# A change to a kernel

A Trainium2 kernel in raw Bass. Each change is traced through the code before it is run; then its result is given, and at the end why.

## The inputs

The reference program's inputs, by name, type and shape:

~~~text
L0_attn_x: float32 [4, 512, 128]
L0_attn_Wq: float32 [128, 128]
L0_attn_bq: float32 [128]
L0_attn_Wk: float32 [128, 128]
L0_attn_bk: float32 [128]
L0_attn_Wv: float32 [128, 128]
L0_attn_bv: float32 [128]
L0_ffn_W_enc: float32 [128, 256]
L0_ffn_b_enc: float32 [256]
L0_ffn_W_s2c: float32 [256, 64]
L0_ffn_b_s2c: float32 [64]
L0_ffn_Wr: float32 [64, 8]
L0_ffn_br: float32 [8]
L0_ffn_W1: float32 [8, 64, 128]
L0_ffn_b1: float32 [8, 128]
L0_ffn_W2: float32 [8, 128, 64]
L0_ffn_b2: float32 [8, 64]
L0_ffn_W_c2s: float32 [64, 256]
L0_ffn_b_c2s: float32 [256]
L0_ffn_W_dec: float32 [256, 128]
L0_ffn_b_dec: float32 [128]
L0_ffn_ln_g: float32 [128]
L0_ffn_ln_b: float32 [128]
~~~

## The kernel

This version passes the check below. Parts that the changes do not touch are left out, as marked.

~~~python
from contextlib import ExitStack
import concourse.bass as bass
from concourse import mybir
ALU = mybir.AluOpType
ACT = mybir.ActivationFunctionType
AX_X = mybir.AxisListType.X
F32 = mybir.dt.float32
F32R = mybir.dt.float32r
BF16 = mybir.dt.bfloat16
U32 = mybir.dt.uint32
P = 128
EPS = 1e-5
# ... lines 13 to 18 left out
):
    B, S, D = x.shape
    H = W_enc.shape[1]
    M = W_s2c.shape[1]
# ... lines 23 to 28 stand in the diff
    R_Q, R_K, R_ENC, R_C2S, R_B1 = 0, 1, 2, 2 + HC, 2 + 2 * HC
    R_S2C = R_B1 + E
    ROWS = R_S2C + 1
    x_dram = x.rearrange("b (p t) d -> b p t d", t=T)
    out_dram = out.rearrange("b (p t) d -> b p t d", t=T)
    with ExitStack() as ctx:
        def sb(name, shape, dt=F32):
            return ctx.enter_context(nc.sbuf_tensor(name, shape, dt))
        def psum(name):
            return ctx.enter_context(nc.psum_tensor(name, [P, 512], F32))
        def sem(name):
            return ctx.enter_context(nc.semaphore(name))
        ident = sb("ident", [P, P])
# ... lines 42 to 48 stand in the diff
        bv_all = sb("bv_all", [P, D])
        bias_rows = sb("bias_rows", [ROWS, P])
        bias_cols = sb("bias_cols", [P, ROWS])
        bias_half = sb("bias_half", [P, 2 * HC])
        bq_scaled = sb("bq_scaled", [P, 1])
        w_enc = sb("w_enc", [P, H])
        w_s2c_raw = sb("w_s2c_raw", [P, HC, M])
        w_s2c = sb("w_s2c", [P, HC, 2, M])
# ... lines 57 to 69 left out
        w_c2s_hi = sb("w_c2s_hi", [P, H], F32R)
        w_c2s_lo = sb("w_c2s_lo", [P, H], F32R)
        w_dec_raw = sb("w_dec_raw", [P, HC, D])
        w_dec = sb("w_dec", [P, HC, D])
# ... lines 74 to 81 left out
        x_in = sb("x_in", [P, B, T, D])
        x_mid = sb("x_mid", [P, B, T, D])
        x_out = sb("x_out", [P, B, T, D])
        xn = sb("xn", [P, 2, T, D])
# ... lines 86 to 90 left out
        prob_sum = sb("prob_sum", [P, 2, T])
        probs = sb("probs", [P, 2, T, S])
        probsT = sb("probsT", [P, 2, T, T, P])
        attn = sb("attn", [P, 2, T, D])
        hn = sb("hn", [P, 2, T, D])
        hT = sb("hT", [P, 2, S])
        spikes = sb("spikes", [P, 2, HC, S])
# ... lines 98 to 113 left out
        moe_parts = sb("moe_parts", [P, 2, S], F32R)
        spikes2 = sb("spikes2", [P, 2, HC, S])
        z1 = sb("z1", [P, 2, T, D])
        z = sb("z", [P, 2, T, D])
        zn = sb("zn", [P, 2, T, D])
        LN_X, LN_ATT, LN_MID, LN_DEC, LN_Z = range(5)
        stats = sb("stats", [P, 5, 2, T, 6])
        mean_var = sb("mean_var", [P, 5, 2, T, 2])
# ... lines 122 to 142 stand in the diff
        d_qkv = sem("d_qkv")
        d_rows = sem("d_rows")
# ... lines 145 to 153 left out
        d_out = sem("d_out")
        g_zero = sem("g_zero")
        g_const = sem("g_const")
# ... lines 157 to 169 stand in the diff
        pe_bcont = sem("pe_bcont")
        pe_bdec = sem("pe_bdec")
# ... lines 172 to 177 left out
        pe_o = sem("pe_o")
# ... lines 179 to 188 left out
        a_q = sem("a_q")
        a_k = sem("a_k")
        a_exp = sem("a_exp")
        a_pT = sem("a_pT")
        a_hT = sem("a_hT")
        a_enc = sem("a_enc")
        a_cont = sem("a_cont")
        a_e2 = sem("a_e2")
        a_h = sem("a_h")
        a_c2s = sem("a_c2s")
# ... lines 199 to 204 left out
        v_bdec = sem("v_bdec")
        v_stats = [sem(f"v_stats{n}") for n in range(5)]
        v_mv = [sem(f"v_mv{n}") for n in range(5)]
        v_xn = sem("v_xn")
# ... lines 209 to 214 stand in the diff
        v_logit = sem("v_logit")
        v_top = sem("v_top")
# ... lines 217 to 219 left out
        v_gated = sem("v_gated")
# ... lines 221 to 224 left out
        v_z1 = sem("v_z1")
        v_z = sem("v_z")
        v_zn = sem("v_zn")
        v_out = sem("v_out")
        block = ctx.enter_context(nc.Block())
        @block.sync
        def _(sp):
            def row(vec, n=1):
                return vec.rearrange("(a d) -> a d", a=n)
            sp.dma_start(x_in[:, 0], x_dram[0]).then_inc(d_x[0], 16)
            sp.dma_start(wq[:, :], Wq).then_inc(d_qkv, 16)
            sp.dma_start(bias_rows[R_Q:R_Q + 1, :], row(bq)).then_inc(d_rows, 16)
            sp.dma_start(bias_rows[R_K:R_K + 1, :], row(bk)).then_inc(d_rows, 16)
            sp.dma_start(wk[:, :], Wk).then_inc(d_qkv, 16)
            sp.dma_start(bias_rows[R_ENC:R_ENC + HC, :], row(b_enc, HC)).then_inc(d_rows, 16)
            sp.dma_start(bias_rows[R_C2S:R_C2S + HC, :], row(b_c2s, HC)).then_inc(d_rows, 16)
            sp.dma_start(bias_rows[R_B1:R_B1 + E, :], b1).then_inc(d_rows, 16)
            for half in range(2):
                sp.dma_start(bias_rows[R_S2C:R_S2C + 1, half * M:(half + 1) * M], row(b_s2c)).then_inc(d_rows, 16)
            sp.dma_start(wv[:, :], Wv).then_inc(d_qkv, 16)
            sp.dma_start(bv_all[:, :], bv.partition_broadcast(P)).then_inc(d_qkv, 16)
            sp.dma_start(x_in[:, 1], x_dram[1]).then_inc(d_x[1], 16)
            sp.dma_start(w_s2c_raw[:, :, :], W_s2c.rearrange("(c p) m -> p c m", p=P)).then_inc(d_s2c, 16)
            for half in range(2):
                sp.dma_start(w1_raw[half * M:(half + 1) * M], W1.rearrange("e m h -> m e h")).then_inc(d_w1, 16)
            sp.dma_start(w_enc[:, :], W_enc).then_inc(d_enc, 16)
            sp.dma_start(w_r[:, :], Wr).then_inc(d_router, 16)
            sp.dma_start(br_all[:, :], br.partition_broadcast(P)).then_inc(d_router, 16)
            sp.dma_start(b2_all[:, :], b2.rearrange("e m -> (e m)").partition_broadcast(P)).then_inc(d_b2, 16)
            sp.dma_start(w2[:, :, :], W2.rearrange("e h m -> h e m")).then_inc(d_w2, 16)
            sp.dma_start(w_dec_raw[:, :, :], W_dec.rearrange("(c p) d -> p c d", p=P)).then_inc(d_dec, 16)
            sp.dma_start(b_dec_row[:, :], row(b_dec)).then_inc(d_dec, 16)
            for half in range(2):
                sp.dma_start(w_c2s_raw[half * M:(half + 1) * M], W_c2s).then_inc(d_c2s, 16)
            sp.dma_start(x_in[:, 2], x_dram[2]).then_inc(d_x[2], 16)
            sp.dma_start(g_all[:, :], ln_g.partition_broadcast(P)).then_inc(d_ln, 16)
# ... lines 261 to 269 stand in the diff
            nc.gpsimd.memset(warm[:, :], 0.0).then_inc(g_warm, 1)
            nc.gpsimd.memset(minus_half[:, :], -0.5).then_inc(g_const, 1)
# ... lines 272 to 298 stand in the diff
            nc.gpsimd.memset(b_dec_stack[:, :], 0.0).then_inc(g_zero_rows, 1)
            nc.gpsimd.memset(b2_stack[:, :], 0.0).then_inc(g_zero_rows, 1)
            for e in range(E):
# ... lines 302 to 320 stand in the diff
                act.wait_ge(pe_xnT, b + 1)
                nc.scalar.activation(xnT[:, b % 2], ps_a[:, :], ACT.Identity).then_inc(a_xnT, 1)
            def q_out(b):
                act.wait_ge(pe_q, b + 1)
                nc.scalar.activation(qT[:, b % 2], ps_a[:, :], ACT.Identity, bias=bq_scaled[:, :],
                                     scale=SCALE).then_inc(a_q, 1)
            def k_out(b):
                act.wait_ge(pe_k, b + 1)
                nc.scalar.activation(kT[:, b % 2], ps_a[:, :], ACT.Identity,
                                     bias=bias_cols[:, R_K:R_K + 1]).then_inc(a_k, 1)
            def exps(b, t):
                act.wait_ge(v_max, T * b + t + 1)
                nc.scalar.activation(probs[:, b % 2, t], ps_s[t % 2][:, :], ACT.Exp, bias=neg_max[:, b % 2, t:t + 1],
                                     accum_out=prob_sum[:, b % 2, t:t + 1]).then_inc(a_exp, 1)
            def pT_out(b, t):
                act.wait_ge(pe_pT, T * b + t + 1)
                nc.scalar.activation(probsT[:, b % 2, t], ps_t[:, :].rearrange("p (k q) -> p k q", k=T),
                                     ACT.Identity).then_inc(a_pT, 1)
            def hT_out(b):
                act.wait_ge(pe_hT, b + 1)
# ... lines 341 to 347 stand in the diff
                if b == 0:
                    act.wait_ge(v_bcont, 1)
                nc.scalar.activation(cont[:, b % 2], slot(F_CONT)[:, :], ACT.Identity,
                                     bias=b_cont[:, :]).then_inc(a_cont, 1)
# ... lines 352 to 354 left out
            def relu(b, e):
                act.wait_ge(pe_h, E * b + e + 1)
                if e == 0 and b >= 1:
                    act.wait_ge(pe_y, T * b)
                nc.scalar.activation(hidden[:, e], slot(F_H + e)[:, :], ACT.Relu,
# ... lines 360 to 379 stand in the diff
            act.wait_ge(v_bias2, 3)
            q_out(0)
            xnT_out(1)
            exps(0, 0)
            pT_out(0, 0)
            q_out(1)
            exps(0, 1)
            pT_out(0, 1)
            exps(0, 2)
            k_out(1)
            pT_out(0, 2)
# ... lines 391 to 413 stand in the diff
                    pT_out(n, 1)
                relu(b, 3)
# ... lines 416 to 442 stand in the diff
                pe.wait_ge(v_xn, T * (b + 1))
                if b == 0:
                    pe.wait_ge(g_const, 2)
# ... lines 446 to 452 stand in the diff
            def project_q(b):
# ... lines 454 to 456 left out
                nc.tensor.matmul(ps_a[:, :], wq[:, :], xnT[:, b % 2], start=True, stop=True).then_inc(pe_q, 1)
            def project_k(b):
                if b >= 1:
                    pe.wait_ge(a_q, b + 1)
                nc.tensor.matmul((ps_a if b else ps_s[1])[:, :], wk[:, :], xnT[:, b % 2],
                                 start=True, stop=True).then_inc(pe_k, 1)
            def project_v(b):
                if b >= 1:
                    pe.wait_ge(a_k, b)
                for t in range(T):
                    mm = nc.tensor.matmul((ps_a if b else ps_t)[:, t * P:(t + 1) * P],
                                          xnT[:, b % 2, t * P:(t + 1) * P], wv[:, :], start=True, stop=True)
                mm.then_inc(pe_v, 1)
            def scores(b, t):
                if t == 0 and b == 0:
                    pe.wait_ge(a_q, 1)
                    pe.wait_ge(v_k0, 1)
                elif t == 0:
                    pe.wait_ge(a_k, b)
                if T * b + t >= 2:
                    pe.wait_ge(a_exp, T * b + t - 1)
                nc.tensor.matmul(ps_s[t % 2][:, :], qT[:, b % 2, t * P:(t + 1) * P], kT[:, b % 2],
                                 start=True, stop=True).then_inc(pe_s, 1)
            def turn_probs(b, t):
                pe.wait_ge(a_exp, T * b + t + 1)
                if T * b + t >= 1:
                    pe.wait_ge(a_pT, T * b + t)
                else:
                    pe.wait_ge(v_v, 1)
                for k in range(T):
                    mm = nc.tensor.transpose(ps_t[:, k * P:(k + 1) * P], probs[:, b % 2, t, k * P:(k + 1) * P],
                                             ident[:, :])
                mm.then_inc(pe_pT, 1)
            def attend(b, t):
# ... lines 491 to 507 stand in the diff
            def encode(b, c):
                pe.wait_ge(a_hT, b + 1)
# ... lines 510 to 524 stand in the diff
                mm.then_inc(pe_cont, 1)
            def route(b):
# ... lines 527 to 532 stand in the diff
                mm.then_inc(pe_logit, 1)
            def hidden_units(b, e):
                if e == 0:
# ... lines 536 to 543 stand in the diff
                    pe.wait_ge(a_h, E * b + e - 2)
                nc.tensor.matmul(slot(F_H + e)[:, :], w1_hi[:, e], cont_parts[:, b % 2], start=True, stop=False)
                nc.tensor.matmul(slot(F_H + e)[:, :], w1_lo[:, e], cont_parts[:, b % 2], start=False,
                                 stop=True).then_inc(pe_h, 1)
            def expert_out(b, t):
# ... lines 549 to 552 left out
                if t == T - 1:
                    pe.wait_ge(v_gated, T * b + 1)
                if t < T - 1:
                    pe.wait_ge(a_h, E * b + E - 2 + t)
                y = slot(F_Y + t)
                nc.tensor.matmul(y[:, :], ones_bf[:, :], b2_stack[:, :], start=True, stop=False)
                for e in range(E):
                    if t == 0:
                        pe.wait_ge(a_h, E * b + e + 1)
                    mm = nc.tensor.matmul(y[:, e * M:(e + 1) * M], hidden[:, e, t * P:(t + 1) * P], w2[:, e],
                                          start=False, stop=(e == E - 1))
                mm.then_inc(pe_y, 1)
            def turn_moe(b):
                pe.wait_ge(v_moe2, T * (b + 1))
                for t in range(T):
                    mm = nc.tensor.transpose(slot(F_MT)[:, t * P:(t + 1) * P],
                                             moe[:, b % 2, t].rearrange("p a m -> p (a m)"), ident[:, :])
# ... lines 570 to 580 stand in the diff
                if b == 0:
                    pe.wait_ge(v_bdec, 8)
                for t in range(T):
                    d = slot(F_DEC)[:, t * P:(t + 1) * P]
                    nc.tensor.matmul(d, ones_bf[:, :], b_dec_stack[:, :], start=True, stop=False)
                    for c in range(HC):
                        mm = nc.tensor.matmul(d, spikes2[:, b % 2, c, t * P:(t + 1) * P], w_dec[:, c],
                                              start=False, stop=(c == HC - 1))
                mm.then_inc(pe_dec, 1)
            turn_x(0)
            pe.wait_ge(d_rows, 16 * 7)
            nc.tensor.transpose(ps_o[:, 0:ROWS], bias_rows[:, :], ident[0:ROWS, 0:ROWS]).then_inc(pe_bias, 1)
            project_q(0)
            project_k(0)
            project_v(0)
            turn_x(1)
            scores(0, 0)
            scores(0, 1)
            project_q(1)
            turn_probs(0, 0)
            pe.wait_ge(g_s2c, 2)
            pe.wait_ge(g_const, 4)
            pe.wait_ge(v_bias, 1)
            for c in range(HC):
                mm = nc.tensor.matmul(ps_o[:, 0:1], w_s2c[:, c], ones[:, 0:1], start=(c == 0), stop=(c == HC - 1))
            mm.then_inc(pe_bcont, 1)
            scores(0, 2)
            pe.wait_ge(v_bcont, 1)
            attend(0, 0)
            turn_probs(0, 1)
            scores(0, 3)
            project_k(1)
            attend(0, 1)
            turn_probs(0, 2)
            project_v(1)
            attend(0, 2)
# ... lines 617 to 649 stand in the diff
                    scores(n, 3)
# ... lines 651 to 664 stand in the diff
                expert_out(b, 1)
                if more2:
                    turn_x(m)
                expert_out(b, 2)
                if more2:
                    project_q(m)
# ... lines 671 to 710 stand in the diff
                                        bv_all[:, :].unsqueeze(1).to_broadcast([P, T, D]), ALU.add).then_inc(v_v, 1)
            def row_max(b, t):
# ... lines 713 to 730 stand in the diff
                dve.wait_ge(v_hi, b + 1)
                nc.vector.tensor_tensor(cont_parts[M:P, b % 2], cont[M:P, b % 2],
                                        cont_parts[M:P, b % 2].bitcast(F32), ALU.subtract).then_inc(v_cont, 1)
            def router_top(b):
                i = b % 2
                dve.wait_ge(pe_logit, b + 1)
                nc.vector.tensor_tensor(logits[:, i], slot(F_LOGIT)[:, 0:T * E].rearrange("p (t e) -> p t e", t=T),
                                        br_all[:, :].unsqueeze(1).to_broadcast([P, T, E]), ALU.add).then_inc(v_logit, 1)
                dve.wait_ge(v_logit, b + 1)
                for t in range(T):
                    nc.vector.max(top[:, i, t], logits[:, i, t]).then_inc(v_top, 1)
                for t in range(T):
                    dve.wait_ge(v_top, T * b + t + 1)
                    nc.vector.max_index(top_no[:, i, t], top[:, i, t], logits[:, i, t]).then_inc(v_topno, 1)
                nc.vector.tensor_tensor(top_diff[:, i], top[:, i, :, 1], top[:, i, :, 0], ALU.subtract).then_inc(v_diff, 1)
            def router_gates(b):
# ... lines 747 to 765 left out
                nc.vector.tensor_tensor(gate[:, i], pick1[:, i], pick2[:, i], ALU.add).then_inc(v_gate, 2)
# ... lines 767 to 769 left out
            def combine(b, t):
# ... lines 771 to 775 left out
                nc.vector.tensor_tensor(gated[:, n % 2], slot(F_Y + t)[:, :].rearrange("p (e m) -> p e m", e=E),
                                        gate[:, b % 2, t].unsqueeze(2).to_broadcast([P, E, M]),
                                        ALU.mult).then_inc(v_gated, 1)
                if t >= 1:
                    double(b, t - 1)
                dve.wait_ge(v_gated, n + 1)
                nc.vector.tensor_reduce(moe[:, b % 2, t, 0], gated[:, n % 2].rearrange("p e m -> p m e"), AX_X,
                                        ALU.add).then_inc(v_moe, 1)
                if t == T - 1:
                    double(b, t)
            def split_moe(b):
                dve.wait_ge(pe_moeT, b + 1)
                nc.vector.tensor_copy(moe_parts[:, b % 2], slot(F_MT)[:, :]).then_inc(v_mhi, 1)
                dve.wait_ge(v_mhi, b + 1)
                nc.vector.tensor_tensor(moe_parts[M:P, b % 2], slot(F_MT)[M:P, :],
# ... lines 791 to 818 stand in the diff
            nc.vector.tensor_copy(bias_cols[:, :], ps_o[:, 0:ROWS]).then_inc(v_bias, 1)
            dve.wait_ge(v_bias, 1)
            nc.vector.tensor_scalar(bq_scaled[:, :], bias_cols[:, R_Q:R_Q + 1], SCALE, None, ALU.mult).then_inc(v_bias2, 1)
            nc.vector.tensor_scalar(bias_half[:, 0:HC], bias_cols[:, R_ENC:R_ENC + HC], 0.5, None,
                                    ALU.mult).then_inc(v_bias2, 1)
            nc.vector.tensor_scalar(bias_half[:, HC:2 * HC], bias_cols[:, R_C2S:R_C2S + HC], 0.5, None,
                                    ALU.mult).then_inc(v_bias2, 1)
# ... lines 826 to 828 left out
            nc.vector.tensor_scalar(kT[:, 0], ps_s[1][:, :], bias_cols[:, R_K:R_K + 1], None, ALU.add).then_inc(v_k0, 1)
            add_bv(0)
            row_max(0, 0)
            row_max(0, 1)
            dve.wait_ge(pe_bcont, 1)
            nc.vector.tensor_tensor(b_cont[:, :], ps_o[:, 0:1], bias_cols[:, R_S2C:R_S2C + 1], ALU.add).then_inc(
                v_bcont, 1)
            row_max(0, 2)
            dve.wait_ge(d_w1, 32)
            nc.vector.tensor_copy(w1_hi[:, :, :], w1_raw[:, :, :]).then_inc(v_w1, 1)
            row_max(0, 3)
            dve.wait_ge(v_w1, 1)
# ... lines 841 to 848 stand in the diff
                nc.vector.tensor_tensor(rest, row, hi, ALU.subtract).then_inc(s, 1)
                dve.wait_ge(s, base + 2)
                nc.vector.tensor_copy(mid, rest).then_inc(s, 1)
                dve.wait_ge(s, base + 3)
# ... lines 853 to 860 stand in the diff
            dve.wait_ge(g_zero_rows, 2)
# ... lines 862 to 867 stand in the diff
                if b == 1:
# ... lines 869 to 884 stand in the diff
                    nc.vector.tensor_copy(w_c2s_hi[:, :], w_c2s_raw[:, :]).then_inc(v_c2s, 1)
# ... lines 886 to 916 stand in the diff
        "L0_ffn_ln_g", "L0_ffn_ln_b"]
# ... lines 918 to 933 left out
~~~

## The check

Each version is built for the chip and then run in the instruction-level simulator with its race detector on. The run must end, and the outputs must be finite and agree with the reference within bounds. A version can fail by a data race, a semaphore race, a deadlock, NaN or inf, wrong values, a read of memory that it has not written, or a refusal by the build. The simulator fills memory that was never written with NaN and refuses most reads of bytes that still belong to an earlier tile. The race detector takes semaphore waits and drains, with what follows from them, as order. Queue order serves between TensorE's matmuls and transposes, except in the row-tile case below; on another engine it does not order a compute instruction's write after an earlier compute instruction's read, whatever the distance. It also counts as data races, when nothing orders them, two engines on one PSUM bank and 32-partition quadrant, reads included; two matmuls from different row tiles of one tiling mode into one bank and quadrant; and two Pool instructions in which different Q7 cores both read or both write the same 16 partitions, the cores being counted from each operand's start partition. A wait on an engine's compute instruction covers its earlier compute instructions. Most reads of SBUF or PSUM bytes last written under another tensor's name are refused, padding included.

## Change 1, to the kernel above

~~~diff
--- before.py
+++ after.py
@@ -23,6 +23,7 @@
     E = Wr.shape[1]
     EH = W1.shape[2]
     T = S // P
+    TH = T // 2
     HC = H // P
     assert D == P and EH == P and M == 64 and E == 8 and T * D == 512 and E * M == 512
     SCALE = float(D) ** -0.5
@@ -42,7 +43,7 @@
         ones = sb("ones", [P, P])
         ones_bf = sb("ones_bf", [P, P], BF16)
         expert_no = sb("expert_no", [P, E])
-        minus_half = sb("minus_half", [P, T])
+        minus_half = sb("minus_half", [P, TH])
         wq = sb("wq", [P, D])
         wk = sb("wk", [P, D])
         wv = sb("wv", [P, D])
@@ -122,21 +123,15 @@
         eps_term = sb("eps_term", [P, 2, T])
         var_eps = sb("var_eps", [P, 5, 2, T])
         rstd = sb("rstd", [P, 5, 2, T])
-        neg_mean = sb("neg_mean", [P, 5, 2, T])
-        shift = sb("shift", [P, 5, 2, T])
         warm = sb("warm", [P, 1])
         ps_s = [psum("ps_s0"), psum("ps_s1")]
         ps_t = psum("ps_t")
         ps_a = psum("ps_a")
         ps_o = psum("ps_o")
         ring = [psum("ps_f0"), psum("ps_f1"), psum("ps_f2")]
-        F_ENC, F_CONT, F_LOGIT, F_H = 0, HC, 1 + HC, 2 + HC
+        F_HT, F_ENC, F_MT, F_C2S, F_CONT, F_DEC, F_LOGIT, F_H = 0, (1, 3), 2, (4, 5), 6, 7, 8, 9
         F_Y = F_H + E
-        F_MT = F_Y + T
-        F_HT = F_MT + 1
-        F_C2S = F_HT + 1
-        F_DEC = F_C2S + HC
-        assert (F_DEC + 1) % 3 == 0
+        assert (F_Y + T) % 3 == 0
         def slot(product):
             return ring[product % 3]
         d_x = [sem(f"d_x{b}") for b in range(B)]
@@ -157,13 +152,9 @@
         g_s2c = sem("g_s2c")
         g_dec = sem("g_dec")
         g_zero_rows = sem("g_zero_rows")
-        g_eps = [sem(f"g_eps{n}") for n in range(5)]
-        g_shift = [sem(f"g_shift{n}") for n in range(5)]
         g_warm = sem("g_warm")
-        v_negm = [sem(f"v_negm{n}") for n in range(5)]
+        v_veps = [sem(f"v_veps{n}") for n in range(5)]
         v_k0 = sem("v_k0")
-        a_attn = sem("a_attn")
-        a_hn = sem("a_hn")
         a_warm = sem("a_warm")
         g_rstd = [sem(f"g_rstd{n}") for n in range(5)]
         pe_bias = sem("pe_bias")
@@ -209,6 +200,8 @@
         v_v = sem("v_v")
         v_max = sem("v_max")
         v_epst = sem("v_epst")
+        v_attn = sem("v_attn")
+        v_hn = sem("v_hn")
         v_mid = sem("v_mid")
         v_hi = sem("v_hi")
         v_cont = sem("v_cont")
@@ -261,9 +254,11 @@
             sp.dma_start(b_all[:, :], ln_b.partition_broadcast(P)).then_inc(d_ln, 16)
             sp.dma_start(x_in[:, 3], x_dram[3]).then_inc(d_x[3], 16)
             for b in range(B):
-                sp.wait_ge(v_out, b + 1)
-                sp.dma_start(out_dram[b], x_out[:, b]).then_inc(d_out, 16)
-            sp.wait_ge(d_out, 16 * B)
+                for h in range(2):
+                    part = slice(TH * h, TH * (h + 1))
+                    sp.wait_ge(v_out, 2 * b + h + 1)
+                    sp.dma_start(out_dram[b, :, part], x_out[:, b, part]).then_inc(d_out, 16)
+            sp.wait_ge(d_out, 16 * 2 * B)
         @block.gpsimd
         def _(pool):
             nc.gpsimd.memset(ident[:, :], 0.0).then_inc(g_zero, 1)
@@ -272,27 +267,17 @@
             pool.wait_ge(g_zero, 1)
             nc.gpsimd.affine_select(out=ident[:, :], in_=ident[:, :], compare_op=ALU.not_equal, fill=1.0, base=0,
                                     pattern=[[-1, P]], channel_multiplier=1).then_inc(g_const, 1)
-            def inverse_std(n, b):
-                i = b % 2
-                pool.wait_ge(v_mv[n], T * (b + 1))
-                variance = mean_var[:, n, i, :, 1]
-                if n == LN_ATT:
-                    pool.wait_ge(v_epst, b + 1)
-                    nc.gpsimd.tensor_tensor(var_eps[:, n, i], variance, eps_term[:, i], ALU.add).then_inc(g_eps[n], 1)
-                else:
-                    nc.gpsimd.tensor_scalar(var_eps[:, n, i], variance, EPS, None, ALU.add).then_inc(g_eps[n], 1)
-                pool.wait_ge(g_eps[n], b + 1)
-                nc.gpsimd.tensor_tensor(rstd[:, n, i], var_eps[:, n, i], minus_half[:, :], ALU.pow).then_inc(
-                    g_rstd[n], 1)
-                if n in (LN_ATT, LN_MID):
-                    pool.wait_ge(g_rstd[n], b + 1)
-                    pool.wait_ge(v_negm[n], b + 1)
-                    nc.gpsimd.tensor_tensor(shift[:, n, i], neg_mean[:, n, i], rstd[:, n, i], ALU.mult).then_inc(
-                        g_shift[n], 1)
-            inverse_std(LN_X, 0)
+            def inverse_std(n, b, h):
+                part = (slice(None), n, b % 2, slice(TH * h, TH * (h + 1)))
+                pool.wait_ge(v_veps[n], 2 * b + h + 1)
+                nc.gpsimd.tensor_tensor(rstd[part], var_eps[part], minus_half[:, :], ALU.pow).then_inc(g_rstd[n], 1)
+            pool.wait_ge(g_const, 2)
+            for h in range(2):
+                inverse_std(LN_X, 0, h)
             nc.gpsimd.memset(ones[:, :], 1.0).then_inc(g_const, 1)
             nc.gpsimd.memset(ones_bf[:, :], 1.0).then_inc(g_const, 1)
-            inverse_std(LN_X, 1)
+            for h in range(2):
+                inverse_std(LN_X, 1, h)
             pool.wait_ge(d_s2c, 16)
             for half in range(2):
                 nc.gpsimd.tensor_scalar(w_s2c[:, :, half], w_s2c_raw[:, :, :], 0.5, None, ALU.mult).then_inc(g_s2c, 1)
@@ -302,19 +287,18 @@
                 nc.gpsimd.memset(expert_no[:, e:e + 1], float(e)).then_inc(g_const, 1)
             pool.wait_ge(d_dec, 32)
             nc.gpsimd.tensor_scalar(w_dec[:, :, :], w_dec_raw[:, :, :], 0.5, None, ALU.mult).then_inc(g_dec, 1)
-            inverse_std(LN_ATT, 0)
-            inverse_std(LN_MID, 0)
-            for b in range(B):
-                if b >= 1:
-                    inverse_std(LN_DEC, b - 1)
-                    inverse_std(LN_Z, b - 1)
-                if b + 2 < B:
-                    inverse_std(LN_X, b + 2)
-                if b + 1 < B:
-                    inverse_std(LN_ATT, b + 1)
-                    inverse_std(LN_MID, b + 1)
-            inverse_std(LN_DEC, B - 1)
-            inverse_std(LN_Z, B - 1)
+            for n in (LN_ATT, LN_MID):
+                for h in range(2):
+                    inverse_std(n, 0, h)
+            for b in range(B + 1):
+                for n in (LN_DEC, LN_Z):
+                    for h in range(2 if b >= 1 else 0):
+                        inverse_std(n, b - 1, h)
+                for h in range(2 if b + 2 < B else 0):
+                    inverse_std(LN_X, b + 2, h)
+                for h in range(2 if b + 1 < B else 0):
+                    inverse_std(LN_ATT, b + 1, h)
+                    inverse_std(LN_MID, b + 1, h)
         @block.scalar
         def _(act):
             def xnT_out(b):
@@ -341,7 +325,7 @@
                 nc.scalar.activation(hT[:, b % 2], slot(F_HT)[:, :], ACT.Identity).then_inc(a_hT, 1)
             def encode(b, c):
                 act.wait_ge(pe_enc, HC * b + c + 1)
-                nc.scalar.activation(spikes[:, b % 2, c], slot(F_ENC + c)[:, :], ACT.Tanh,
+                nc.scalar.activation(spikes[:, b % 2, c], slot(F_ENC[c])[:, :], ACT.Tanh,
                                      bias=bias_half[:, c:c + 1], scale=0.5).then_inc(a_enc, 1)
             def cont_out(b):
                 act.wait_ge(pe_cont, b + 1)
@@ -360,20 +344,8 @@
                                      bias=bias_cols[:, R_B1 + e:R_B1 + e + 1]).then_inc(a_h, 1)
             def spike(b, c):
                 act.wait_ge(pe_c2s, HC * b + c + 1)
-                nc.scalar.activation(spikes2[:, b % 2, c], slot(F_C2S + c)[:, :], ACT.Tanh,
+                nc.scalar.activation(spikes2[:, b % 2, c], slot(F_C2S[c])[:, :], ACT.Tanh,
                                      bias=bias_half[:, HC + c:HC + c + 1], scale=0.5).then_inc(a_c2s, 1)
-            def attn_norm(b):
-                act.wait_ge(g_shift[LN_ATT], b + 1)
-                for t in range(T):
-                    nc.scalar.activation(attn[:, b % 2, t], ps_o[:, t * P:(t + 1) * P], ACT.Identity,
-                                         bias=shift[:, LN_ATT, b % 2, t:t + 1],
-                                         scale=rstd[:, LN_ATT, b % 2, t:t + 1]).then_inc(a_attn, 1)
-            def mid_norm(b):
-                act.wait_ge(g_shift[LN_MID], b + 1)
-                for t in range(T):
-                    nc.scalar.activation(hn[:, b % 2, t], x_mid[:, b, t], ACT.Identity,
-                                         bias=shift[:, LN_MID, b % 2, t:t + 1],
-                                         scale=rstd[:, LN_MID, b % 2, t:t + 1]).then_inc(a_hn, 1)
             act.wait_ge(g_warm, 1)
             nc.scalar.activation(warm[:, :], warm[:, :], ACT.Exp).then_inc(a_warm, 1)
             xnT_out(0)
@@ -391,23 +363,20 @@
             exps(0, 3)
             pT_out(0, 3)
             exps(1, 0)
-            attn_norm(0)
-            mid_norm(0)
+            exps(1, 1)
             hT_out(0)
+            for c in range(HC):
+                encode(0, c)
+            cont_out(0)
             for b in range(B):
                 n, m = b + 1, b + 2
                 more, more2 = n < B, m < B
-                encode(b, 0)
-                encode(b, 1)
-                if more:
-                    exps(n, 1)
-                cont_out(b)
+                relu(b, 0)
                 if more:
                     pT_out(n, 0)
-                relu(b, 0)
+                relu(b, 1)
                 if more:
                     exps(n, 2)
-                relu(b, 1)
                 relu(b, 2)
                 second_exp(b)
                 if more:
@@ -416,27 +385,29 @@
                 if more:
                     exps(n, 3)
                 relu(b, 4)
+                if more:
+                    pT_out(n, 2)
                 relu(b, 5)
-                if more:
-                    pT_out(n, 2)
                 relu(b, 6)
+                if more:
+                    pT_out(n, 3)
                 relu(b, 7)
-                if more:
-                    pT_out(n, 3)
                 if more2:
                     xnT_out(m)
-                if more:
-                    attn_norm(n)
-                if more2:
                     q_out(m)
                     k_out(m)
                 if more:
-                    mid_norm(n)
                     hT_out(n)
+                    for c in range(HC):
+                        encode(n, c)
+                if more2:
+                    exps(m, 0)
                 for c in range(HC):
                     spike(b, c)
-                if more2:
-                    exps(m, 0)
+                if more:
+                    cont_out(n)
+                if more2:
+                    exps(m, 1)
         @block.tensor
         def _(pe):
             def turn_x(b):
@@ -446,7 +417,7 @@
                 elif b == 1:
                     pe.wait_ge(a_q, 1)
                 else:
-                    pe.wait_ge(v_v, b)
+                    pe.wait_ge(v_attn, T * (b - 1) + TH)
                 for t in range(T):
                     mm = nc.tensor.transpose(ps_a[:, t * P:(t + 1) * P], xn[:, b % 2, t], ident[:, :])
                 mm.then_inc(pe_xnT, 1)
@@ -491,17 +462,19 @@
                 pe.wait_ge(a_pT, T * b + t + 1)
                 if t == 0:
                     pe.wait_ge(v_v, b + 1)
-                    if b >= 1:
-                        pe.wait_ge(a_attn, T * b)
+                if t == 0 and b == 0:
+                    pe.wait_ge(a_q, 2)
+                if t == TH and b >= 1:
+                    pe.wait_ge(v_attn, T * b)
                 for k in range(T):
-                    mm = nc.tensor.matmul(ps_o[:, t * P:(t + 1) * P], probsT[:, b % 2, t, k], v[:, b % 2, k],
+                    mm = nc.tensor.matmul((ps_o if t >= TH or b == 0 else ps_a)[:, t * P:(t + 1) * P], probsT[:, b % 2, t, k], v[:, b % 2, k],
                                           start=(k == 0), stop=(k == T - 1))
-                if t == T - 1:
+                if t % TH == TH - 1:
                     mm.then_inc(pe_o, 1)
             def turn_h(b):
-                pe.wait_ge(a_hn, T * (b + 1))
+                pe.wait_ge(v_hn, T * (b + 1))
                 if b >= 1:
-                    pe.wait_ge(v_gated, T * b)
+                    pe.wait_ge(v_gated, T * b - 2)
                 for t in range(T):
                     mm = nc.tensor.transpose(slot(F_HT)[:, t * P:(t + 1) * P], hn[:, b % 2, t], ident[:, :])
                 mm.then_inc(pe_hT, 1)
@@ -510,15 +483,13 @@
                 if b == 0:
                     pe.wait_ge(d_enc, 16)
                 else:
-                    pe.wait_ge(a_c2s, HC * b - 1 + c)
-                nc.tensor.matmul(slot(F_ENC + c)[:, :], w_enc[:, c * P:(c + 1) * P], hT[:, b % 2],
+                    pe.wait_ge(v_gated, T * b - 1)
+                nc.tensor.matmul(slot(F_ENC[c])[:, :], w_enc[:, c * P:(c + 1) * P], hT[:, b % 2],
                                  start=True, stop=True).then_inc(pe_enc, 1)
             def to_cont(b):
                 pe.wait_ge(a_enc, HC * (b + 1))
                 if b == 0:
                     pe.wait_ge(g_s2c, 2)
-                else:
-                    pe.wait_ge(v_z1, T * b)
                 for c in range(HC):
                     mm = nc.tensor.matmul(slot(F_CONT)[:, :], w_s2c[:, c], spikes[:, b % 2, c],
                                           start=(c == 0), stop=(c == HC - 1))
@@ -527,6 +498,8 @@
                 pe.wait_ge(a_cont, b + 1)
                 if b == 0:
                     pe.wait_ge(d_router, 32)
+                else:
+                    pe.wait_ge(a_c2s, HC * b)
                 for t in range(T):
                     mm = nc.tensor.matmul(slot(F_LOGIT)[:, t * E:(t + 1) * E], cont[0:M, b % 2, t * P:(t + 1) * P],
                                           w_r[:, :], start=True, stop=True)
@@ -536,8 +509,8 @@
                     pe.wait_ge(v_cont, b + 1)
                     if b == 0:
                         pe.wait_ge(v_w1, 2)
-                if e == 1:
-                    pe.wait_ge(a_cont, b + 1)
+                if e == 1 and b >= 1:
+                    pe.wait_ge(v_z1, T * b)
                 if e == 2:
                     pe.wait_ge(v_logit, b + 1)
                 if e >= 3:
@@ -570,11 +543,13 @@
                 mm.then_inc(pe_moeT, 1)
             def to_spikes(b, c):
                 pe.wait_ge(v_mparts, b + 1)
+                if b + 1 < B:
+                    pe.wait_ge(a_enc, HC * (b + 1) + 1)
                 if b == 0:
                     pe.wait_ge(v_c2s, 2)
-                nc.tensor.matmul(slot(F_C2S + c)[:, :], w_c2s_hi[:, c * P:(c + 1) * P], moe_parts[:, b % 2],
+                nc.tensor.matmul(slot(F_C2S[c])[:, :], w_c2s_hi[:, c * P:(c + 1) * P], moe_parts[:, b % 2],
                                  start=True, stop=False)
-                nc.tensor.matmul(slot(F_C2S + c)[:, :], w_c2s_lo[:, c * P:(c + 1) * P], moe_parts[:, b % 2],
+                nc.tensor.matmul(slot(F_C2S[c])[:, :], w_c2s_lo[:, c * P:(c + 1) * P], moe_parts[:, b % 2],
                                  start=False, stop=True).then_inc(pe_c2s, 1)
             def decode(b):
                 pe.wait_ge(a_c2s, HC * (b + 1))
@@ -617,33 +592,30 @@
             turn_probs(0, 3)
             attend(0, 3)
             scores(1, 0)
+            scores(1, 1)
             pe.wait_ge(g_dec, 1)
             pe.wait_ge(a_pT, T)
             for c in range(HC):
                 nc.tensor.matmul(ps_t[:, 0:D], ones[:, :], w_dec[:, c], start=(c == 0), stop=False)
             nc.tensor.matmul(ps_t[:, 0:D], ones[0:1, :], b_dec_row[:, :], start=False, stop=True).then_inc(pe_bdec, 1)
             turn_h(0)
+            for c in range(HC):
+                encode(0, c)
+            to_cont(0)
+            route(0)
+            pe.wait_ge(v_bdec, 2)
             for b in range(B):
                 n, m = b + 1, b + 2
                 more, more2 = n < B, m < B
-                encode(b, 0)
-                encode(b, 1)
-                if more:
-                    scores(n, 1)
-                to_cont(b)
-                if b == 0:
-                    pe.wait_ge(v_bdec, 2)
+                hidden_units(b, 0)
                 if more:
                     turn_probs(n, 0)
-                route(b)
+                hidden_units(b, 1)
                 if more:
                     scores(n, 2)
-                hidden_units(b, 0)
-                hidden_units(b, 1)
+                hidden_units(b, 2)
                 if more:
                     attend(n, 0)
-                hidden_units(b, 2)
-                if more:
                     turn_probs(n, 1)
                 hidden_units(b, 3)
                 if more:
@@ -651,14 +623,13 @@
                 hidden_units(b, 4)
                 if more:
                     attend(n, 1)
+                    turn_probs(n, 2)
                 hidden_units(b, 5)
-                if more:
-                    turn_probs(n, 2)
                 hidden_units(b, 6)
-                hidden_units(b, 7)
                 if more:
                     attend(n, 2)
                     turn_probs(n, 3)
+                hidden_units(b, 7)
                 expert_out(b, 0)
                 if more:
                     attend(n, 3)
@@ -671,40 +642,59 @@
                 expert_out(b, 3)
                 if more2:
                     project_k(m)
+                if more:
+                    turn_h(n)
+                if more2:
+                    project_v(m)
+                if more:
+                    encode(n, 0)
                 turn_moe(b)
-                if more2:
-                    project_v(m)
-                if more:
-                    turn_h(n)
+                if more:
+                    encode(n, 1)
+                if more2:
+                    scores(m, 0)
                 for c in range(HC):
                     to_spikes(b, c)
-                if more2:
-                    scores(m, 0)
+                if more:
+                    to_cont(n)
                 decode(b)
+                if more:
+                    route(n)
+                if more2:
+                    scores(m, 1)
         @block.vector
         def _(dve):
-            def statistics(n, b, source):
-                for t in range(T):
+            def statistics(n, b, h, source):
+                tiles = range(TH * h, TH * (h + 1))
+                part = slice(TH * h, TH * (h + 1))
+                for t in tiles:
                     nc.vector.bn_stats(stats[:, n, b % 2, t], source(t)).then_inc(v_stats[n], 1)
-                for t in range(T):
+                for t in tiles:
                     dve.wait_ge(v_stats[n], T * b + t + 1)
                     nc.vector.bn_aggr(mean_var[:, n, b % 2, t], stats[:, n, b % 2, t]).then_inc(v_mv[n], 1)
-                if n in (LN_ATT, LN_MID):
-                    dve.wait_ge(v_mv[n], T * (b + 1))
-                    nc.vector.tensor_scalar(neg_mean[:, n, b % 2], mean_var[:, n, b % 2, :, 0], -1.0, None,
-                                            ALU.mult).then_inc(v_negm[n], 1)
+                dve.wait_ge(v_mv[n], T * b + TH * (h + 1))
+                if n == LN_ATT:
+                    nc.vector.tensor_tensor(var_eps[:, n, b % 2, part], mean_var[:, n, b % 2, part, 1],
+                                            eps_term[:, b % 2, part], ALU.add).then_inc(v_veps[n], 1)
+                else:
+                    nc.vector.tensor_scalar(var_eps[:, n, b % 2, part], mean_var[:, n, b % 2, part, 1], EPS, None,
+                                            ALU.add).then_inc(v_veps[n], 1)
+            def normed(n, b, h, source, result, done):
+                dve.wait_ge(g_rstd[n], 2 * b + h + 1)
+                for t in range(TH * h, TH * (h + 1)):
+                    nc.vector.tensor_scalar(result(t), source(t), mean(n, b, t), inv(n, b, t), ALU.subtract,
+                                            ALU.mult).then_inc(done, 1)
             def mean(n, b, t):
                 return mean_var[:, n, b % 2, t, 0:1]
             def inv(n, b, t):
                 return rstd[:, n, b % 2, t:t + 1]
             def x_stats(b):
                 dve.wait_ge(d_x[b], 16)
-                statistics(LN_X, b, lambda t: x_in[:, b, t])
+                for h in range(2):
+                    statistics(LN_X, b, h, lambda t: x_in[:, b, t])
             def x_norm(b):
-                dve.wait_ge(g_rstd[LN_X], b + 1)
-                for t in range(T):
-                    nc.vector.tensor_scalar(xn[:, b % 2, t], x_in[:, b, t], mean(LN_X, b, t), inv(LN_X, b, t),
-                                            ALU.subtract, ALU.mult).then_inc(v_xn, 1)
+                for h in range(2):
+                    normed(LN_X, b, h, lambda t: x_in[:, b, t], lambda t: xn[:, b % 2, t], v_xn)
             def add_bv(b):
                 dve.wait_ge(pe_v, b + 1)
                 nc.vector.tensor_tensor(v[:, b % 2], (ps_a if b else ps_t)[:, :].rearrange("p (t d) -> p t d", t=T),
@@ -713,18 +703,26 @@
                 dve.wait_ge(pe_s, T * b + t + 1)
                 nc.vector.tensor_reduce(neg_max[:, b % 2, t:t + 1], ps_s[t % 2][:, :], AX_X, ALU.max,
                                         negate=True).then_inc(v_max, 1)
-            def attn_stats(b):
-                dve.wait_ge(a_exp, T * (b + 1))
-                nc.vector.scalar_tensor_tensor(eps_term[:, b % 2], prob_sum[:, b % 2], EPS, prob_sum[:, b % 2],
-                                               ALU.mult, ALU.mult).then_inc(v_epst, 1)
-                dve.wait_ge(pe_o, b + 1)
-                statistics(LN_ATT, b, lambda t: ps_o[:, t * P:(t + 1) * P])
-            def add_attn(b):
-                dve.wait_ge(a_attn, T * (b + 1))
-                nc.vector.tensor_tensor(x_mid[:, b], attn[:, b % 2], x_in[:, b], ALU.add).then_inc(v_mid, 1)
-            def mid_stats(b):
-                dve.wait_ge(v_mid, b + 1)
-                statistics(LN_MID, b, lambda t: x_mid[:, b, t])
+            def attn_out(b, t):
+                return (ps_o if t >= TH or b == 0 else ps_a)[:, t * P:(t + 1) * P]
+            def attn_stats(b, h):
+                dve.wait_ge(a_exp, T * b + TH * (h + 1))
+                part = slice(TH * h, TH * (h + 1))
+                nc.vector.scalar_tensor_tensor(eps_term[:, b % 2, part], prob_sum[:, b % 2, part], EPS,
+                                               prob_sum[:, b % 2, part], ALU.mult, ALU.mult).then_inc(v_epst, 1)
+                dve.wait_ge(v_epst, 2 * b + h + 1)
+                dve.wait_ge(pe_o, 2 if b == 0 else 2 * b + h + 1)
+                statistics(LN_ATT, b, h, lambda t: attn_out(b, t))
+            def mid_stats(b, h):
+                normed(LN_ATT, b, h, lambda t: attn_out(b, t), lambda t: attn[:, b % 2, t], v_attn)
+                dve.wait_ge(v_attn, T * b + TH * (h + 1))
+                part = slice(TH * h, TH * (h + 1))
+                nc.vector.tensor_tensor(x_mid[:, b, part], attn[:, b % 2, part], x_in[:, b, part],
+                                        ALU.add).then_inc(v_mid, 1)
+                dve.wait_ge(v_mid, 2 * b + h + 1)
+                statistics(LN_MID, b, h, lambda t: x_mid[:, b, t])
+            def mid_norm(b, h):
+                normed(LN_MID, b, h, lambda t: x_mid[:, b, t], lambda t: hn[:, b % 2, t], v_hn)
             def split_cont(b):
                 dve.wait_ge(a_cont, b + 1)
                 nc.vector.tensor_copy(cont_parts[:, b % 2], cont[:, b % 2]).then_inc(v_hi, 1)
@@ -791,28 +789,26 @@
                                         moe_parts[M:P, b % 2].bitcast(F32), ALU.subtract).then_inc(v_mparts, 1)
             def dec_stats(b):
                 dve.wait_ge(pe_dec, b + 1)
-                statistics(LN_DEC, b, lambda t: slot(F_DEC)[:, t * P:(t + 1) * P])
-                dve.wait_ge(v_mv[LN_DEC], T * (b + 1))
+                for h in range(2):
+                    statistics(LN_DEC, b, h, lambda t: slot(F_DEC)[:, t * P:(t + 1) * P])
                 for t in range(T):
                     nc.vector.scalar_tensor_tensor(z1[:, b % 2, t], slot(F_DEC)[:, t * P:(t + 1) * P],
                                                    mean(LN_DEC, b, t), g_all[:, :], ALU.subtract,
                                                    ALU.mult).then_inc(v_z1, 1)
-            def dec_norm(b):
-                dve.wait_ge(g_rstd[LN_DEC], b + 1)
-                for t in range(T):
+            def z_stats(b, h):
+                dve.wait_ge(g_rstd[LN_DEC], 2 * b + h + 1)
+                for t in range(TH * h, TH * (h + 1)):
                     dve.wait_ge(v_z1, T * b + t + 1)
                     nc.vector.scalar_tensor_tensor(z[:, b % 2, t], z1[:, b % 2, t], inv(LN_DEC, b, t), b_all[:, :],
                                                    ALU.mult, ALU.add).then_inc(v_z, 1)
-            def z_stats(b):
-                dve.wait_ge(v_z, T * (b + 1))
-                statistics(LN_Z, b, lambda t: z[:, b % 2, t])
-            def z_norm(b):
-                dve.wait_ge(g_rstd[LN_Z], b + 1)
-                for t in range(T):
-                    nc.vector.tensor_scalar(zn[:, b % 2, t], z[:, b % 2, t], mean(LN_Z, b, t), inv(LN_Z, b, t),
-                                            ALU.subtract, ALU.mult).then_inc(v_zn, 1)
-                dve.wait_ge(v_zn, T * (b + 1))
-                nc.vector.tensor_tensor(x_out[:, b], zn[:, b % 2], x_mid[:, b], ALU.add).then_inc(v_out, 1)
+                dve.wait_ge(v_z, T * b + TH * (h + 1))
+                statistics(LN_Z, b, h, lambda t: z[:, b % 2, t])
+            def z_norm(b, h):
+                normed(LN_Z, b, h, lambda t: z[:, b % 2, t], lambda t: zn[:, b % 2, t], v_zn)
+                dve.wait_ge(v_zn, T * b + TH * (h + 1))
+                part = slice(TH * h, TH * (h + 1))
+                nc.vector.tensor_tensor(x_out[:, b, part], zn[:, b % 2, part], x_mid[:, b, part],
+                                        ALU.add).then_inc(v_out, 1)
             x_stats(0)
             x_norm(0)
             dve.wait_ge(pe_bias, 1)
@@ -841,8 +837,14 @@
             nc.vector.tensor_tensor(w1_lo[:, :, :], w1_raw[:, :, :], w1_hi[:, :, :].bitcast(F32),
                                     ALU.subtract).then_inc(v_w1, 1)
             add_bv(1)
-            attn_stats(0)
+            attn_stats(0, 0)
+            attn_stats(0, 1)
             row_max(1, 0)
+            mid_stats(0, 0)
+            mid_stats(0, 1)
+            row_max(1, 1)
+            mid_norm(0, 0)
+            mid_norm(0, 1)
             def split_row(row, rest, hi, mid, stack, s, base):
                 nc.vector.tensor_copy(hi, row).then_inc(s, 1)
                 dve.wait_ge(s, base + 1)
@@ -853,8 +855,6 @@
                 nc.vector.tensor_copy(stack[0:1], hi[0:1]).then_inc(s, 1)
                 nc.vector.tensor_copy(stack[32:33], mid[32:33]).then_inc(s, 1)
                 nc.vector.tensor_tensor(stack[64:65], rest[64:65], mid[64:65], ALU.subtract).then_inc(s, 1)
-            add_attn(0)
-            mid_stats(0)
             dve.wait_ge(pe_bdec, 1)
             nc.vector.tensor_copy(b_dec_sum[:, :], ps_t[:, 0:D]).then_inc(v_bdec, 2)
             dve.wait_ge(d_b2, 16)
@@ -862,6 +862,7 @@
             split_row(b2_all[:, :], b2_rest[:, :], b2_hi[:, :], b2_mid[:, :], b2_stack[:, :], v_b2, 0)
             dve.wait_ge(v_bdec, 2)
             split_row(b_dec_sum[:, :], b_dec_rest[:, :], b_dec_hi[:, :], b_dec_mid[:, :], b_dec_stack[:, :], v_bdec, 2)
+            split_cont(0)
             for b in range(B):
                 n, m = b + 1, b + 2
                 more, more2 = n < B, m < B
@@ -869,16 +870,9 @@
                     dve.wait_ge(d_ln, 32)
                 if b >= 1:
                     dec_stats(b - 1)
-                if more:
+                router_top(b)
+                if b >= 1 and more:
                     row_max(n, 1)
-                if b >= 1:
-                    dec_norm(b - 1)
-                split_cont(b)
-                if more:
-                    row_max(n, 2)
-                router_top(b)
-                if b >= 1:
-                    z_stats(b - 1)
                 if b == 0:
                     dve.wait_ge(d_c2s, 32)
                     dve.wait_ge(g_const, 12)
@@ -886,31 +880,46 @@
                     dve.wait_ge(v_c2s, 1)
                     nc.vector.tensor_tensor(w_c2s_lo[:, :], w_c2s_raw[:, :], w_c2s_hi[:, :].bitcast(F32),
                                             ALU.subtract).then_inc(v_c2s, 1)
+                for h in range(2 if b >= 1 else 0):
+                    z_stats(b - 1, h)
+                if more:
+                    row_max(n, 2)
+                for h in range(2 if b >= 1 else 0):
+                    z_norm(b - 1, h)
                 router_gates(b)
                 if more:
                     row_max(n, 3)
-                if b >= 1:
-                    z_norm(b - 1)
                 if more2:
                     x_stats(m)
+                if more:
+                    attn_stats(n, 0)
+                if more2:
                     x_norm(m)
+                if more:
+                    mid_stats(n, 0)
                 combine(b, 0)
                 if more:
-                    attn_stats(n)
+                    attn_stats(n, 1)
+                    mid_norm(n, 0)
                 combine(b, 1)
                 if more:
-                    add_attn(n)
-                    mid_stats(n)
+                    mid_stats(n, 1)
                 combine(b, 2)
+                if more:
+                    mid_norm(n, 1)
                 combine(b, 3)
+                if more2:
+                    add_bv(m)
                 split_moe(b)
                 if more2:
-                    add_bv(m)
                     row_max(m, 0)
+                if more:
+                    split_cont(n)
             dec_stats(B - 1)
-            dec_norm(B - 1)
-            z_stats(B - 1)
-            z_norm(B - 1)
+            for h in range(2):
+                z_stats(B - 1, h)
+            for h in range(2):
+                z_norm(B - 1, h)
 _INS = ["L0_attn_x", "L0_attn_Wq", "L0_attn_bq", "L0_attn_Wk", "L0_attn_bk", "L0_attn_Wv", "L0_attn_bv",
         "L0_ffn_W_enc", "L0_ffn_b_enc", "L0_ffn_W_s2c", "L0_ffn_b_s2c", "L0_ffn_Wr", "L0_ffn_br", "L0_ffn_W1",
         "L0_ffn_b1", "L0_ffn_W2", "L0_ffn_b2", "L0_ffn_W_c2s", "L0_ffn_b_c2s", "L0_ffn_W_dec", "L0_ffn_b_dec",
~~~

### Trace

1. The diff in order.
- `TH = 2`; `minus_half` becomes [P, 2]; `neg_mean` and `shift` go.
- Ring products are renumbered: F_HT 0, F_ENC (1,3), F_MT 2, F_C2S (4,5), F_CONT 6, F_DEC 7, F_LOGIT 8, F_H 9..16, F_Y 17..20.
- `g_eps`, `g_shift`, `v_negm`, `a_attn`, `a_hn` go; `v_veps`, `v_attn`, `v_hn` come.
- Sync stores halves of `x_out`, counted on `v_out` and `d_out`.
- Pool keeps only the `ALU.pow`, per half.
- ACT loses both norms and is reordered.
- PE: `attend` writes `ps_a` for t < 2 when b >= 1; ring waits change; the order changes.
- DVE: statistics, norms and adds go by halves and are reordered.

2. Ring slots, product % 3. HT 0, ENC 1 and 0, MT 2, C2S 1 and 2, CONT 0, DEC 1, LOGIT 2, H 0,1,2,0,1,2,0,1, Y 2,0,1,2. The assert holds: 21 % 3 = 0. PE order at the end of trip b, with n = b+1: Y0..Y3, HT(n), ENC0(n), MT(b), ENC1(n), C2S0, C2S1, CONT(n), DEC(b), LOGIT(n), H0(n). The slots run 2,0,1,2,0,1,2,0,1,2,0,1,2,0, so each product displaces the one three earlier.

3. Is each displaced reader finished? With b = 0, n = 1:
- HT(1) displaces Y1: `v_gated` >= T*1-2 = 2, which is combine(0,1).
- ENC0(1) displaces Y2: `v_gated` >= 3.
- MT(0) displaces Y3: `v_moe2` >= 4 follows the last gated product.
- ENC1(1) displaces HT(1): `a_hT` >= 2.
- C2S0 displaces ENC0(1): `a_enc` >= 3.
- C2S1 displaces MT: `v_mparts` >= 1, the last reader.
- CONT(1) displaces ENC1: `a_enc` >= 4.
- DEC(0) displaces C2S0: `a_c2s` >= 2.
- LOGIT(1) displaces C2S1: `a_c2s` >= HC*1 = 2.
- H0(1) displaces CONT: `v_cont` >= 2, and split_cont waited on `a_cont`.
- H1(1) displaces DEC: `v_z1` >= 4, after the bn_stats reads on the same engine.
- H2 displaces LOGIT: `v_logit`.
- H3 onward: `a_h` >= 8b+e-2. Y0, Y1, Y2 displace H5, H6, H7 under `a_h` >= 8b+6, +7, +8; Y3 displaces Y0 under `v_gated` >= 4b+1.
For b = 0, H1 displaces ENC0(0), and to_cont(0) already waited for `a_enc` 2. On the last trip `b + 1 < B` skips the `a_enc` wait; C2S0 then displaces Y2, covered by `v_mparts`. No bank of the ring is written under a reader.

4. `ps_a` now holds attention tiles. Sequence for batch 1: turn_x, q, k, v, attend(1,0), attend(1,1), then turn_x(2). attend(1,0) waits `v_v` >= 2, so add_bv(1) has read the bank. DVE reads it after `pe_o` >= 2*1+0+1 = 3: two increments from batch 0 and one from attend(1,1). attend(1,2) goes to `ps_o`, so no bank is shared during those reads. turn_x(2) waits `v_attn` >= 4*1+2 = 6, the last `ps_a` norm. For batch 3 it is 10. `ps_o`: attend(1,2) waits `v_attn` >= 4, all of batch 0. In batch 0 everything is in `ps_o`, and both DVE halves wait for `pe_o` 2. The `start=True` of tile 1 clears written-bits over the bank, not data, as the Trainium skill's PSUM page says, and tile 0's group is already complete.

5. `ps_t` and the decoder bias: `pe.wait_ge(v_bdec, 2)` now stands before the loop, and turn_probs(1,0) comes after it. The copy of `ps_t` gives that 2 in one increment. Covered.

6. Pool. The variance waits left with the old code; do data still arrive ordered? DVE waits `v_mv` before writing `var_eps`, then increments `v_veps`; Pool waits 2b+h+1. `pool.wait_ge(g_const, 2)` covers `minus_half`. Overwriting `rstd` two batches later: Pool's `v_veps` wait covers the earlier DVE reads. Overwriting `var_eps`: the `g_rstd` wait in `normed` or `z_stats` covers Pool's read. Slices are [P, 2] on both inputs, a legal SBUF operand for Pool.

7. DVE against itself, where queue order does not protect. `eps_term`: `v_epst` >= 2b+h+1 before its read, and its reader is behind `g_rstd`. `attn`: `v_attn` wait, then `v_mid`. `z`: `v_z` wait. `zn`: `v_zn` wait; its reader, the `x_out` add, increments only `v_out`, which DVE never waits on. Is the batch 2 write of `zn` loose? DVE later waits `v_stats`, from instructions after that add, and a wait covers earlier ones. Closed. `mean_var[LN_MID]` and `hn` are followed by `v_hn`, turn_h and a DVE wait on `pe_logit`. `prob_sum` of batch 2 is written by exps(2,0), behind row_max(2,0), which follows attn_stats(0,*).

8. Cross-engine reuse: `cont[n % 2]` is overwritten by cont_out(n); ACT has waited on `pe_h` of batch n-2, and PE there waited for `v_cont`. `cont_parts` is rewritten after DVE waited for `pe_y` of the older batch.

9. Deadlock, prologue. DVE attn_stats(0,*) wants `a_exp` 4 and `pe_o` 2; PE reaches attend(0,3) without needing them. The new `a_q` 2 wait needs project_q(1), issued earlier. scores(1,1) needs `a_exp` 4; row_max(1,1) precedes mid_norm(0), and ACT runs exps(1,1) before hT_out(0). split_cont(0) needs cont_out(0), placed before relu(0,0).

10. Trip b = 0. ACT relu0, pT(1,0), relu1, exps(1,2): scores(1,2) needs `a_exp` 5, done. relu2, second_exp, then router_gates and row_max(1,3) proceed. Line 414 gives pT(1,1), line 415 relu3; then exps(1,3), relu4, pT(1,2), relu5, relu6, pT(1,3), relu7 match PE's H4, turn 2, H5, H6, turn 3, H7. DVE reaches mid_stats(1,0) before combine(0,0); it needs only attend(1,1). combine(0,2) needs expert_out(0,2), behind turn_x(2), whose `v_attn` 6 is already given. turn_h(1) needs `v_hn` 8, issued before combine(0,3). add_bv(2) precedes split_moe, and project_v(2) precedes turn_moe. exps(2,0) stands before spike(0,0); row_max(2,0) needs scores(2,0), issued before to_spikes.

11. Trips b = 1 and last. exps(2,1) waits for row_max(2,1), after dec_stats(0) and router_top(1); both need decode(0) and route(1), whose ACT partners, spike and cont_out(1), come before exps(2,1). Pool order in trip 1, DEC0, Z0, X3, ATT/MID(2,h0), ATT/MID(2,h1), equals DVE's. With B = 4, Pool's b = 4 serves DEC and Z of batch 3. Row maxima cover 1..3 in each trip, 0 at the end. `d_out` ends at 16*2*4 = 128.

12. Left-out lines (`double`, `second_exp`, the head of `combine`) cannot be checked; no printed line shows them relying on a removed semaphore. The riskiest new access is attention output in `ps_a` overwritten by turn_x(b), closed by `pe.wait_ge(v_attn, T * (b - 1) + TH)`. No fault remains; the forecast is a pass.

Verdict before the run: it passes the check (chance of passing: 86 in 100).

### Result

The version passed the check.

## Why change 1 passed

A near version failed with a data race:

~~~text
RaceCondition: Single-core race (core 0)
READ(minus_half) without proper synchronization with prior op WRITE(minus_half) which is Pool instruction #7, but this READ is only synchronized with Pool instructions through #5.
Prior Instruction I-102 :  PL Memset out=[dt.float32@minus_half_set:[[2, 128], [1, 2]]] mode=Const constant=3204448256  update:S[g_const]++1
Current Instruction I-108 :  PL TensorTensor wait:S[v_veps0]>=1 out=[dt.float32@rstd_set:[[40, 128], [1, 2]]] in=[dt.float32@var_eps_set:[[40, 128], [1, 2]], dt.float32@minus_half_set:[[2, 128], [1, 2]]] op=AluOpType.pow  update:S[g_rstd0]++1
~~~

From that version to this one:

~~~diff
--- before.py
+++ after.py
@@ -272,4 +272,5 @@
                 pool.wait_ge(v_veps[n], 2 * b + h + 1)
                 nc.gpsimd.tensor_tensor(rstd[part], var_eps[part], minus_half[:, :], ALU.pow).then_inc(g_rstd[n], 1)
+            pool.wait_ge(g_const, 2)
             for h in range(2):
                 inverse_std(LN_X, 0, h)
@@ -287,16 +288,16 @@
             pool.wait_ge(d_dec, 32)
             nc.gpsimd.tensor_scalar(w_dec[:, :, :], w_dec_raw[:, :, :], 0.5, None, ALU.mult).then_inc(g_dec, 1)
+            for n in (LN_ATT, LN_MID):
+                for h in range(2):
+                    inverse_std(n, 0, h)
             for b in range(B + 1):
-                for h in range(2 if b >= 1 else 0):
-                    inverse_std(LN_DEC, b - 1, h)
-                for h in range(2 if b >= 1 else 0):
-                    inverse_std(LN_Z, b - 1, h)
-                for h in range(2 if 2 <= b + 1 < B else 0):
-                    inverse_std(LN_X, b + 1, h)
-                if b < B:
-                    inverse_std(LN_ATT, b, 0)
-                    inverse_std(LN_MID, b, 0)
-                    inverse_std(LN_ATT, b, 1)
-                    inverse_std(LN_MID, b, 1)
+                for n in (LN_DEC, LN_Z):
+                    for h in range(2 if b >= 1 else 0):
+                        inverse_std(n, b - 1, h)
+                for h in range(2 if b + 2 < B else 0):
+                    inverse_std(LN_X, b + 2, h)
+                for h in range(2 if b + 1 < B else 0):
+                    inverse_std(LN_ATT, b + 1, h)
+                    inverse_std(LN_MID, b + 1, h)
         @block.scalar
         def _(act):
@@ -378,7 +379,7 @@
                     exps(n, 2)
                 relu(b, 2)
+                second_exp(b)
                 if more:
                     pT_out(n, 1)
-                second_exp(b)
                 relu(b, 3)
                 if more:
@@ -882,9 +883,9 @@
                 for h in range(2 if b >= 1 else 0):
                     z_stats(b - 1, h)
-                router_gates(b)
                 if more:
                     row_max(n, 2)
                 for h in range(2 if b >= 1 else 0):
                     z_norm(b - 1, h)
+                router_gates(b)
                 if more:
                     row_max(n, 3)
~~~

The rule comes from the check's text: outside TensorE's matmuls and transposes, the race detector takes only semaphore waits and drains, with what follows from them, as order, and a wait on an engine's compute instruction covers its earlier compute instructions. Pool writes `minus_half` with a memset that increments `g_const`, and `inverse_std` reads it on Pool.

In the old kernel `pool.wait_ge(g_eps[n], b + 1)` stood before each `ALU.pow`. `g_eps` came from a later Pool instruction, so that wait also covered the memset. The change moves the variance add to DVE and removes it. The remaining wait, `v_veps[n]`, follows DVE work and does not cover that memset.

The near version shows the result. I-108, the `pow`, waits only for `S[v_veps0]>=1` and is ordered with Pool through #5, while I-102, the memset of `minus_half`, is #7. Order through #5 likely comes from `pool.wait_ge(g_zero, 1)`.

The differing line that bears on it is `pool.wait_ge(g_const, 2)` before the first `inverse_std`. The `g_const` increments issued by then are the memset's and the `affine_select`'s, so the value 2 needs both. The later `pow` instructions follow the same wait. The ring reuse and the two uses of `ps_a` are closed by the waits that the trace quotes. The pass says nothing of the chip's own behaviour.

The trace in hindsight. Step 6 decided it: it names `pool.wait_ge(g_const, 2)` as cover for `minus_half`, though not that the removed `g_eps` wait had given that cover.

Step 10 is false in "it needs only attend(1,1)": `normed` also waits for `g_rstd[LN_ATT]` >= 3, which Pool supplies.

Step 11 is false in "Row maxima cover 1..3 in each trip": trip 0 has `if b >= 1 and more`, so it takes 2 and 3, with row_max(1,1) in the prologue; the last trip takes none.

Step 8's `pe_y` wait and the place of `second_exp`'s inputs in step 10 rest on left-out lines. The pass settles, for the simulator, the doubts of step 12 about `double`, `second_exp` and the head of `combine`.

To carry over. When a change moves one step of a same-engine chain to another engine, list every earlier write that the removed semaphore wait also covered, constants set by memset included, and find the wait that now orders each one before its first read.
